# A change to a kernel

A Trainium2 kernel in raw Bass. Each change is traced through the code before it is run; then its result is given, and at the end why.

## The inputs

From the reference program:

~~~python
kernel_name = 'mk_gnn_preln_d4_gnn_r32_41ba97'
~~~

The reference program's inputs, by name, type and shape:

~~~text
x: float32 [3125, 128]
src: int32 [103125]
dst: int32 [103125]
edge_attr_64: float32 [103125, 64]
edge_type_100: int32 [103125]
L0_gnn_msg_w1: float32 [192, 128]
L0_gnn_msg_b1: float32 [128]
L0_gnn_msg_w2: float32 [128, 128]
L0_gnn_msg_b2: float32 [128]
L0_gnn_upd_w1: float32 [256, 128]
L0_gnn_upd_b1: float32 [128]
L0_gnn_upd_w2: float32 [128, 128]
L0_gnn_upd_b2: float32 [128]
L1_gnn_W: float32 [128, 128]
L1_gnn_attn: float32 [256]
L1_gnn_rel_emb: float32 [100, 1]
L2_gnn_W: float32 [128, 128]
L2_gnn_b: float32 [128]
L3_gnn_W_self: float32 [128, 128]
L3_gnn_b_self: float32 [128]
L3_gnn_W_neigh: float32 [128, 128]
L3_gnn_b_neigh: float32 [128]
~~~

## The kernel

This version passes the check below. Parts that the changes do not touch are left out, as marked.

~~~python
from contextlib import ExitStack
import concourse.bass as bass
from concourse import mybir
F32 = mybir.dt.float32
F16 = mybir.dt.float16
BF16 = mybir.dt.bfloat16
I32 = mybir.dt.int32
ALU = mybir.AluOpType
ACT = mybir.ActivationFunctionType
AX = mybir.AxisListType
ds = bass.ds
P = 128
D = 128
N = 3125
NT = -(-N // P)
# ... lines 16 to 18 left out
E = 103125
EC = -(-E // P)
ER = E - (P - 1) * EC
# ... lines 22 to 27 stand in the diff
G = 4
RING = 8
BUFS = 4
SUMS = 4
# ... lines 32 to 38 stand in the diff
BANK = 512
CUTS = [(a, min(a + BANK, NP)) for a in range(0, NP, BANK)]
INTERNAL = "Internal"
def back(i, k, n):
    return (i + (k - n) // RING if (k - n) // RING else i), (k - n) % RING
def loads(nc, engine, ap, top):
    return nc.values_load_multi_w_load_instructions(
        ap, engines=[engine], min_val=0, max_val=top,
        skip_runtime_bounds_check_because="the table counts bins: its values are in range by construction")[1]
class Chain:
    def __init__(self, eng, sem, count=None):
        self.eng, self.sem, self.value = eng, sem, [0] if count is None else count
    def __call__(self, ins):
        ins.then_inc(self.sem, 1)
        self.value[0] += 1
        self.eng.wait_ge(self.sem, self.value[0])
# ... lines 55 to 61 stand in the diff
        def tsb(name, shape, dt=F32):
            return top.enter_context(nc.sbuf_tensor(name, shape, dt))
        def sem(name):
            return top.enter_context(nc.semaphore(name))
        X = tsb("X", [P, NT, D])
        H = tsb("H", [P, NT, D])
# ... lines 68 to 88 left out
        c1col = tsb("c1col", [P, 1])
        wa = tsb("wa", [P, 2])
        b2u = tsb("b2u", [NT, D])
# ... lines 92 to 99 stand in the diff
        chained = [0]
        NQ = -(-NT // 4)
        with ExitStack() as srt:
            def sb(name, shape, dt=F32):
                return srt.enter_context(nc.sbuf_tensor(name, shape, dt))
# ... lines 105 to 113 left out
            identh = sb("identh", [P, P], F16)
            runs = sb("runs", [P, NCH, 4 * NT])
            offs = sb("offs", [P, NT])
# ... lines 117 to 124 stand in the diff
                PW = P - 16
                CLEARED = TT // ZR * 7 // 10
                def fb(name, shape, dt=F32):
                    return ctx.enter_context(nc.sbuf_tensor(name, shape, dt))
                raw = fb("raw", [P, 3, EC], I32)
                hi = fb("hi", [P, 2, EC], I32)
                ohd = fb("ohd", [P, 2, SUB, NT], F16)
                ohs = fb("ohs", [P, 2, SUB, QP], F16)
                wraw = [fb("wraw%d" % k, [P, P]) for k in range(2)]
                wturn = fb("wturn", [P, 2, P])
                b2col = fb("b2col", [P, 1])
                at = fb("at", [P, 2])
                c2bc = fb("c2bc", [P, D])
                dcol = fb("dcol", [P, 3], I32)
                dcolf = fb("dcolf", [P, 3])
                iotam = fb("iotam", [P, 4, QP])
                iotaj = fb("iotaj", [P, 4, QP])
                sums25 = fb("sums25", [P, NT])
                same = fb("same", [P, P])
                before = fb("before", [P, P])
                cnt = fb("cnt", [NT, 8, NT])
                cnti = fb("cnti", [NT, 2, NT], I32)
                table = fb("table", [P, 4, TCOL])
                kidx = fb("kidx", [P, 3, TCOL])
                edges = fb("edges", [P, NT])
                junk = fb("junk", [P, 2 * TCOL])
# ... lines 151 to 158 stand in the diff
                px = ctx.enter_context(nc.psum_tensor("pn_px", [P, 2, BANK], F32))
                wt = ctx.enter_context(nc.psum_tensor("w_tp", [P, 4, P], F32))
                tt = ctx.enter_context(nc.psum_tensor("tb_tp", [TCOL, 4, P], F32))
# ... lines 162 to 172 left out
                s_dv = sem("p_counts_to_pe")
                s_tp = sem("p_counts_from_pe")
                s_bo = sem("p_bounce")
                s_w = sem("p_w_turned")
# ... lines 177 to 179 left out
                s_tc = sem("p_tables_copied")
                s_to = sem("p_tables_out")
                block = ctx.enter_context(nc.Block())
                @block.sync
                def _(sp):
# ... lines 185 to 191 left out
                    with sp.Fori(0, CLEARED) as n:
                        sp.dma_start(zv[ds(n, 1)].squeeze(0), zrow[:].rearrange("p k w -> p (k w)")).then_inc(s_zd, 16)
                @block.scalar
                def _(act):
# ... lines 196 to 207 left out
                    act.dma_start(c2bc[:], c2.partition_broadcast(P)).then_inc(s_ld, 16)
                    with nc.allow_non_contiguous_dma(reason="the attention vector as two columns"):
                        act.dma_start(at[:], attn.rearrange("(a d) -> d a", a=2)).then_inc(s_ld, 16)
                    act.dma_start(relt[:], rel.rearrange("r a -> a r").partition_broadcast(P).rearrange("p a r -> p (a r)")).then_inc(s_ld, 16)
# ... lines 212 to 214 left out
                    for t in range(NT):
                        nc.scalar.activation(H[:, t, :], X[:, t, :], ACT.Relu, bias=nbias[:, t:t + 1],
# ... lines 217 to 225 left out
                    act.wait_ge(s_dv, 3)
                    act.dma_start(rowinc.rearrange("(a b) -> a b", a=NT), cnt[:, 6, :]).then_inc(s_bo, 16)
# ... lines 228 to 236 stand in the diff
                        nc.gpsimd.iota(out, pattern=pattern, base=base, channel_multiplier=step,
                                       allow_small_or_imprecise_dtypes=True).then_inc(s_con, 1)
# ... lines 239 to 248 left out
                    line(dcol[:, 0:1], [[0, 1]], step=1)
# ... lines 250 to 252 left out
                    for k in range(3):
                        line(kidx[:, k, :], [[P, TCOL]], base=k - 1, step=1)
# ... lines 255 to 263 left out
                def _(dve):
                    link = Chain(dve, s_ch)
                    lnk = Chain(dve, s_ln["chain"])
                    def onehots(n):
# ... lines 268 to 273 left out
                        nc.vector.tensor_tensor(ohd[:, n % 2, 0:w, :], iota25[:].unsqueeze(1).to_broadcast([P, w, NT]),
                                                tile[:, 0, c].unsqueeze(2).to_broadcast([P, w, NT]),
                                                ALU.is_equal).then_inc(s_oh, 1)
# ... lines 277 to 301 left out
                    nc.vector.scalar_tensor_tensor(nbias[:], mv[:, :, 0], -1.0, rstd[:],
                                                   ALU.mult, ALU.mult).then_inc(s_ln["stats"], 1)
# ... lines 304 to 318 left out
                    dve.wait_ge(s_w, 2)
# ... lines 320 to 325 left out
                    last.then_inc(s_dv, 1)
                    dve.wait_ge(s_w, 3)
# ... lines 328 to 337 left out
                    nc.vector.tensor_copy(cnt[:, 7, 0:1], cnti[:, 1, 0:1]).then_inc(s_dv, 1)
# ... lines 339 to 343 left out
                    nc.vector.tensor_tensor(cnt[:, 6, NT - 1:NT], cnt[:, 7, 0:1], cnt[:, 7, 1:2], ALU.add).then_inc(s_dv, 1)
                    for g in range(NQ):
# ... lines 346 to 350 left out
                        nc.vector.tensor_tensor(pr[:, g % 2, 0:k, :], v, to[:, :, 0, :], ALU.subtract).then_inc(s_pnc, 1)
                        dve.wait_ge(s_pnc, g + 1)
                        link(nc.vector.tensor_copy(to[:, :, 1, :], pr[:, g % 2, 0:k, :]))
                        nc.vector.tensor_tensor(to[:, :, 2, :], pr[:, g % 2, 0:k, :], to[:, :, 1, :], ALU.subtract)
                    link(nc.vector.memset(PN[:, NT, :, :], 0.0))
                    dve.wait_ge(s_ld, 16 * 19)
                    dve.wait_ge(s_w, 4)
# ... lines 358 to 361 left out
                    nc.vector.tensor_tensor(X[:], X[:], c2bc[:].unsqueeze(1).to_broadcast([P, NT, D]), ALU.add)
                    dve.wait_ge(s_tp, 3)
                    nc.vector.tensor_copy(offs[:], wt[:, 3, 0:NT])
# ... lines 365 to 395 stand in the diff
                        pe.wait_ge(s_ln["copied"], g + 1)
                        if g >= 2:
# ... lines 398 to 423 left out
                    for k in range(2):
                        nc.tensor.transpose(wt[:, k, :], wraw[k][:], ident[:]).then_inc(s_w, 1)
# ... lines 426 to 429 left out
                    nc.tensor.transpose(hist[:, 0, P:2 * P], wl["W1"][:], ident[:]).then_inc(s_w, 1)
                    pe.wait_ge(s_wc, 1)
                    nc.tensor.matmul(hist[:, 1, 0:P], wturn[:, 0, :], wl["u1b"][:], start=True, stop=True)
                    nc.tensor.matmul(hist[:, 1, P:P + 2], wturn[:, 1, :], at[:], start=True, stop=True)
                    nc.tensor.matmul(hist[0:NT, 1, 2 * P:3 * P], b2col[:].to_broadcast([P, NT]), wl["u1b"][:], start=True,
                                     stop=True).then_inc(s_w, 1)
                    pe.wait_ge(s_dv, 1)
                    nc.tensor.matmul(wt[0:NT, 2, 0:NT], sums25[:], runs[:, NCH - 1, 3 * NT:4 * NT], start=True, stop=True).then_inc(s_tp, 1)
                    pe.wait_ge(s_dv, 2)
                    nc.tensor.matmul(wt[0:NT, 2, NT:NT + 1], later[0:NT, 0:NT], cnt[:, 7, 0:1], start=True, stop=True).then_inc(s_tp, 1)
                    pe.wait_ge(s_dv, 3)
                    nc.tensor.matmul(wt[:, 3, 0:NT], before[:], runs[:, NCH - 1, 3 * NT:4 * NT], start=True, stop=False)
                    nc.tensor.matmul(wt[:, 3, 0:NT], same[0:NT, :], cnt[:, 4, :], start=False, stop=True).then_inc(s_tp, 1)
# ... lines 443 to 449 stand in the diff
                def sb2(name, shape, dt=F32):
                    return ctx.enter_context(nc.sbuf_tensor(name, shape, dt))
                def pb2(name, shape, dt=F32):
                    return ctx.enter_context(nc.psum_tensor(name, shape, dt))
# ... lines 454 to 462 left out
                rows = sb2("rows", [P, 2, CH, ROW])
# ... lines 464 to 488 left out
                s_tl = sem("s_tables_in")
# ... lines 490 to 516 left out
                def load(eng, i, b, h):
                    c0 = (i * 2 + h) * CH
                    eav = ea[0:(P - 1) * EC, :].rearrange("(p c) d -> p c d", c=EC)
                    eng.dma_start(ef[0:PW, b, h, :, :], eav[0:PW, ds(c0, CH), :]).then_inc(s_row[b][h], 16)
                    eng.dma_start(ef[PW:P - 1, b, h, :, :], eav[PW:P - 1, ds(c0, CH), :]).then_inc(s_row[b][h], 16)
                def load_last(eng, i, b, h, n):
                    c0 = (P - 1) * EC + (i * 2 + h) * CH
                    eng.dma_start(ef[P - 1:P, b, h, 0:n, :], ea[ds(c0, n), :].unsqueeze(0)).then_inc(s_row[b][h], 16)
                @block.sync
                def _(sp):
                    with sp.Fori(CLEARED, TT // ZR) as n:
                        sp.dma_start(zv[ds(n, 1)].squeeze(0), zrow[:].rearrange("p k w -> p (k w)")).then_inc(s_zd, 16)
                    whole = ER // CH // 2
                    even = whole // 2 * 2
                    with sp.Fori(1, even // 2) as m:
# ... lines 532 to 546 left out
                def _(act):
                    act.wait_ge(s_pad, 1)
                    for b in range(2):
# ... lines 550 to 558 stand in the diff
                        if not first:
                            act.wait_ge(s_lk, n - 1)
                        act.wait_ge(s_tt, n + 1)
# ... lines 562 to 567 left out
                    def indices(i, h, first):
# ... lines 569 to 571 left out
                        act.sem_inc(s_ago, 1)
                        nc.scalar.activation(rows[:, h, :, D:D + 2].rearrange("p c k -> p k c"),
                                             lo[:, :, ds((i * 2 + h) * CH, CH)], ACT.Copy)
                        nc.scalar.activation(rows[:, h, :, D + 2:D + 3].squeeze(2), relc[:, h, :], ACT.Copy).then_inc(s_idx, 1)
                    def step(i, first, final):
                        for q in range(PAIRS):
                            act.wait_ge(s_te, i * PAIRS + q + 1)
                            nc.scalar.activation(eT[:, q % 2, :], pe_t[:, q % 2, 0:P], ACT.Copy).then_inc(s_ce, 1)
                            if not (first and q == 0):
                                projected(*prev(i, q))
                            if q == 0:
                                indices(i, 0, first)
                            if q == MEET:
                                indices(i, 1, first)
                            if q == 2:
                                turned(i, 1, first)
                            if q == MEET + 2 and not final:
                                turned(i + 1, 0, False)
                    turned(0, 0, True)
                    step(0, True, False)
                    with act.Fori(1, BODIES - 1) as i:
# ... lines 593 to 599 stand in the diff
                        n = i * 2 + h
                        c = ds(n * CH, CH)
                        if not first:
                            dve.wait_ge(s_lk, n - 1)
                            dve.wait_ge(s_idx, n - 1)
                            dve.sem_inc(s_dgo, 1)
# ... lines 606 to 608 left out
                        nc.vector.tensor_tensor(ohF[:, h, :, :], iota32[:].unsqueeze(1).to_broadcast([P, CH, QP]),
                                                tile[:, 1, c].unsqueeze(2).to_broadcast([P, CH, QP]), ALU.is_equal)
                        nc.vector.tensor_tensor(ohD[:, h, :, :], iota25[:].unsqueeze(1).to_broadcast([P, CH, NT]),
                                                tile[:, 0, c].unsqueeze(2).to_broadcast([P, CH, NT]), ALU.is_equal)
                        nc.vector.tensor_copy(loc[:, h, :], lo[:, 0, c])
                        for j in range(4):
                            b = slice(QP * j, QP * j + QP)
                            last = nc.vector.tensor_tensor(base[b, h, :, j, :], runs[b, ds(n, 1), :].rearrange("p a (q d) -> p (a q) d", d=NT),
                                                           offs[b, :].unsqueeze(1).to_broadcast([QP, 4, NT]), ALU.add)
# ... lines 618 to 633 left out
                    def places(i, h):
# ... lines 635 to 644 left out
                        nc.vector.tensor_tensor(junkL[:], lk[:, 0:CH * NT].rearrange("p (c d) -> p c d", d=NT), ohD[:, h, :, :],
                                                ALU.mult).then_inc(s_lc, 1)
# ... lines 647 to 649 left out
                        nc.vector.scalar_tensor_tensor(posf[:, h, :], look[:, h, :], -1.0, rank[:, h, :], ALU.add,
                                                       ALU.subtract).then_inc(s_lc, 1)
# ... lines 652 to 675 left out
                def _(pe):
# ... lines 677 to 716 left out
                    def step(i, m, b, first, final):
                        for q in range(PAIRS):
                            if q in (0, MEET):
                                pe.wait_ge(s_row[b][q // MEET], m * 48 + 48)
                                if not (first and q == 0):
                                    project(*prev(i, q), first)
                            nc.tensor.matmul(pe_t[:, q % 2, 0:P], efv[b][:, 2 * q * ED:2 * (q + 1) * ED], ident[:], is_transpose=True,
                                             start=True, stop=True).then_inc(s_te, 1)
                            if q not in (0, MEET):
                                project(*prev(i, q), first)
                            h, r = (0, q) if q < MEET else (1, q - MEET)
                            if not (final and h):
                                to = after(i, h)
                                if r == 1:
                                    turn(*to, False)
                                if r in (1, 2, 3, 4):
                                    bin_rows(*to, r - 1, False)
                                if r == 5:
                                    for part in range(3):
                                        lookups(*to, part, False)
# ... lines 737 to 750 left out
                def _(pool):
                    nc.gpsimd.memset(ef[:], 0.0).then_inc(s_pad, 1)
                    nc.gpsimd.memset(rows[:], 0.0).then_inc(s_pad, 1)
                    pool.wait_ge(s_zd, 16 * (TT // ZR))
                    def step(i):
                        for k in range(K):
                            h, c = k // CH, k % CH
                            if c == 0:
                                pool.wait_ge(s_idx, i * 2 + h + 1)
                                pool.wait_ge(s_pos, i * 2 + h + 1)
                            if c in (0, 4, 8):
                                pool.wait_ge(s_cq, i * PAIRS + NEED[h][c // 4])
                                pool.sem_inc(s_go, 1)
                            pool.indirect_dma_start(
                                sortd, bass.IndirectOffsetOnAxis(ap=posi[:, h, c:c + 1], axis=0),
                                rows[:, h, c, :], None).then_inc(s_sc[h], 16)
                    step(0)
                    with pool.Fori(1, BODIES) as i:
                        step(i)
                    for h in range(2):
                        pool.wait_ge(s_sc[h], 16 * CH * BODIES)
        with ExitStack() as ctx:
            def sb(name, shape, dt=F32):
                return ctx.enter_context(nc.sbuf_tensor(name, shape, dt))
            def pb(name, shape, dt=F32):
                return ctx.enter_context(nc.psum_tensor(name, shape, dt))
            iota16 = sb("iota16", [P, P], BF16)
# ... lines 778 to 791 stand in the diff
            ps = pb("ps", [P, 2, BANK])
            s_sz = sem("e_sums_cleared")
# ... lines 794 to 805 left out
            s_ow = sem("e_weighted_onehots")
            s_m = sem("e_pair_products")
# ... lines 808 to 814 stand in the diff
            GROUPS = LOOPS * RING
            def load(eng, m, r):
                eng.dma_start(rt[:, 2 * r:2 * r + 2, :, :].rearrange("p k j w -> p (k j) w"),
                              sv[ds(m, 1)].squeeze(0)).then_inc(s_rt[r], 16)
            def load_freed(eng, i, k, final):
                if k % 2 == 0 and not (final and k):
# ... lines 821 to 826 left out
                        load(eng, (i + 1) * (RING // 2) + k // 2 - 1, k // 2 - 1)
                    else:
# ... lines 829 to 848 stand in the diff
                    n = i * RING + k
                    pool.wait_ge(s_rt[k // 2], i * 16 + 16)
                    if not (first and k < BUFS):
                        pool.wait_ge(s_sp, n - BUFS + 1)
                        pool.wait_ge(s_o16, n - BUFS + 1)
                    pool.sem_inc(s_go, 1)
                    for j in range(G - 1):
                        last = nc.gpsimd.tensor_scalar(ohs[:, k % BUFS, j, :], iota128[:], rt[:, k, j, D + 1:D + 2], None, ALU.is_equal)
                    last.then_inc(s_os, 1)
                def leaky(i, k, first):
# ... lines 859 to 862 left out
                    pool.sem_inc(s_go, 1)
# ... lines 864 to 882 left out
            def _(act):
# ... lines 884 to 889 left out
                def step(i, k, first, final):
                    n = i * RING + k
                    if not (first and k < 2):
                        act.wait_ge(s_x, n - 1)
                    act.wait_ge(s_td, n + 1)
                    nc.scalar.activation(dT[:, k % 2, :, :], pdt[:, k % 2, 0:G, :], ACT.Copy).then_inc(s_cd, 1)
                    if not (first and k < 1):
                        negative(*back(i, k, 1), first)
                    if not (first and k < BUFS):
                        act.wait_ge(s_m, 2 * (n - BUFS) + 2)
                    act.wait_ge(s_os, n + 1)
                    act.wait_ge(s_o3, n + 1)
                    nc.scalar.activation(ohs16[:, k % BUFS, :, :], ohs[:, k % BUFS, :, :], ACT.Copy).then_inc(s_o16, 1)
                    for j in range(G):
                        last = nc.scalar.activation(ohw[:, k % BUFS, j, :], ohd[:, k % BUFS, j, :], ACT.Copy, scale=rt[:, k, j, D + 2:D + 3])
                    last.then_inc(s_ow, 1)
                    if not (first and k == 0):
                        load_freed(act, i, k, final)
                for k in range(RING):
                    step(0, k, True, False)
                with act.Fori(1, LOOPS - 1) as i:
                    for k in range(RING):
                        step(i, k, False, False)
                for k in range(RING):
                    step(LOOPS - 1, k, False, True)
                negative(LOOPS - 1, RING - 1, False)
            @block.tensor
            def _(pe):
                pe.wait_ge(s_k, 1)
                def turn(i, k, first):
# ... lines 920 to 923 left out
                    for j in range(G):
                        last = nc.tensor.transpose(pdt[:, k % 2, j, :], ohd[:, k % BUFS, j, :], ident16[:])
                    last.then_inc(s_td, 1)
                def tiles(hid_of, pair_of, first):
# ... lines 928 to 934 stand in the diff
                    if pair_of:
                        ip, kp = pair_of
                        m = ip * RING + kp
                        pe.wait_ge(s_ow, m + 1)
                    for j in range(G):
                        if pair_of:
                            q = j // 2
                            if j % 2 == 0 and not (first and kp < 1):
                                pe.wait_ge(s_acc, (m - 1) * G + 2 * q + 2)
                            nc.tensor.matmul(pm[:, q, j % 2, 0:P], ohs16[:, kp % BUFS, j, :], ohd[:, kp % BUFS, j, :], start=True, stop=True)
                            last = nc.tensor.matmul(pm[:, q, j % 2, P:2 * P], ohs[:, kp % BUFS, j, :], ohw[:, kp % BUFS, j, :],
# ... lines 946 to 948 left out
                        if hid_of:
                            for part in range(3):
                                last = nc.tensor.matmul(px[:, kh % 2, j, :], dT[:, kh % 2, j, :],
                                                        PN[:, ds(dt[j], 1), part, :].squeeze(1), start=(part == 0), stop=(part == 2))
# ... lines 953 to 963 left out
                def step(i, k, first):
                    one, two = not (first and k < 1), not (first and k < 2)
                    turn(i, k, first)
                    if one:
                        tiles(back(i, k, 1), back(i, k, 2) if two else None, first)
                    if two:
                        group_sums(*back(i, k, 2), first)
                for k in range(RING):
                    step(0, k, True)
                with pe.Fori(1, LOOPS) as i:
                    for k in range(RING):
                        step(i, k, False)
                tiles((LOOPS - 1, RING - 1), (LOOPS - 1, RING - 2), False)
                group_sums(LOOPS - 1, RING - 2, False)
                tiles(None, (LOOPS - 1, RING - 1), False)
                group_sums(LOOPS - 1, RING - 1, False)
            @block.vector
# ... lines 981 to 988 stand in the diff
                    n = i * RING + k
                    dve.wait_ge(s_rt[k // 2], i * 16 + 16)
                    if not (first and k < BUFS):
                        dve.wait_ge(s_m, 2 * (n - BUFS) + 2)
                    nc.vector.tensor_tensor(ohd[:, k % BUFS, :, :], iota16[:].unsqueeze(1).to_broadcast([P, G, P]),
                                            rt[:, k, :, D:D + 1].to_broadcast([P, G, P]), ALU.is_equal).then_inc(s_od, 1)
                def add(i, k, first):
                    n = i * RING + k
                    dve.wait_ge(s_x, n + 1)
# ... lines 998 to 1018 stand in the diff
                    if not (first and k < 1):
                        dve.wait_ge(s_sa, n)
                    Sv = S[:, ds(st, 1), :].squeeze(1)
                    nc.vector.tensor_tensor(Sv, Sv, ps[:, k % 2, 0:D + 1], ALU.add).then_inc(s_sa, 1)
                def source_onehot(i, k, first):
                    n = i * RING + k
                    dve.wait_ge(s_rt[k // 2], i * 16 + 16)
                    if not (first and k < BUFS):
                        dve.wait_ge(s_sp, n - BUFS + 1)
                    nc.vector.tensor_scalar(ohs[:, k % BUFS, G - 1, :], iota128[:], rt[:, k, G - 1, D + 1:D + 2], None,
                                            ALU.is_equal).then_inc(s_o3, 1)
# ... lines 1030 to 1040 stand in the diff
                        dve.wait_ge(s_sz, 1)
# ... lines 1042 to 1052 stand in the diff
                onehots(0, 1, True)
                source_onehot(0, 0, True)
                for k in range(RING):
                    step(0, k, True, False)
                with dve.Fori(1, LOOPS - 1) as i:
                    for k in range(RING):
                        step(i, k, False, False)
                for k in range(RING):
                    step(LOOPS - 1, k, False, True)
# ... lines 1062 to 1069 stand in the diff
        HALF = [(0, 12), (12, NT)]
        assert HALF[0][1] * P % BANK == 0
        with ExitStack() as lay:
# ... lines 1073 to 1082 left out
            with ExitStack() as ctx:
                def sb(name, shape, dt=F32):
                    return ctx.enter_context(nc.sbuf_tensor(name, shape, dt))
                def pb(name, shape, dt=F32):
                    return ctx.enter_context(nc.psum_tensor(name, shape, dt))
# ... lines 1088 to 1101 left out
                s_tc = sem("u_sums_copied")
# ... lines 1103 to 1118 left out
                s_dv = sem("u_scores_dve")
# ... lines 1120 to 1128 left out
                def _(pool):
                    pool.wait_ge(s_od, 2)
                    for c in range(NC):
                        t = tiles(c)
                        k = len(t)
                        nc.gpsimd.tensor_tensor(ODt[:, t[0]:t[0] + k, :], OD[:].unsqueeze(1).to_broadcast([NT, k, P]),
                                                ident[0:NT, t[0]:t[0] + k].unsqueeze(2).to_broadcast([NT, k, P]),
                                                ALU.mult).then_inc(s_or, 1)
                    nc.gpsimd.memset(MX[:], 0.0)
                @block.tensor
                def _(pe):
                    def turn(c):
                        if c >= 2:
                            pe.wait_ge(s_tc, c - 1)
# ... lines 1143 to 1145 left out
                    def hidden(c):
# ... lines 1147 to 1150 left out
                        pe.wait_ge(s_tc, c + 1)
# ... lines 1152 to 1176 left out
                    nc.tensor.transpose(hp[0:NT, 0:P], S[:, 0:NT, D:D + 1].squeeze(2), ident[:]).then_inc(s_od, 1)
# ... lines 1178 to 1192 left out
                    pe.wait_ge(s_dv, 1)
                    nc.tensor.transpose(hp[0:1, 0:P], m1[:], ident[:]).then_inc(s_pe, 1)
                    pe.wait_ge(s_dv, 2)
                    nc.tensor.matmul(hp[:, P:P + 1], ones[0:1, :], m2[:], start=True, stop=True).then_inc(s_pe, 1)
                @block.scalar
                def _(act):
                    nc.scalar.activation(c02[:], c1col[:], ACT.Copy, scale=0.2).then_inc(s_c, 1)
                    act.wait_ge(s_c, 1)
                    def copy(c):
# ... lines 1202 to 1205 left out
                        nc.scalar.activation(ST[:, c % 2, 0:b - a], tp[:, c % 2, 0:b - a], ACT.Copy).then_inc(s_tc, 1)
# ... lines 1207 to 1238 left out
                def _(dve):
# ... lines 1240 to 1260 left out
                    def scale(c):
# ... lines 1262 to 1266 left out
                        nc.vector.scalar_tensor_tensor(nbias[:, a:b], mv[:, a:b, 0], -1.0, rstd[:, a:b],
                                                       ALU.mult, ALU.mult).then_inc(s_nb, 1)
# ... lines 1269 to 1290 left out
                    nc.vector.tensor_reduce(m1[:], ss[:, 0, :], AX.X, ALU.min).then_inc(s_dv, 1)
                    dve.wait_ge(s_pe, 2)
                    nc.vector.tensor_reduce(m2[:], hp[0:1, 0:P], AX.X, ALU.min).then_inc(s_dv, 1)
# ... lines 1294 to 1296 left out
            with ExitStack() as ctx:
# ... lines 1298 to 1306 left out
                def _(sp):
                    def load(s, r):
                        sp.dma_start(ab[:, r, :, :], arv[0, ds(s, 1), :, :, :].squeeze(0)).then_inc(s_ld[r], 16)
# ... lines 1310 to 1314 left out
                def _(act):
                    def step(i, first):
                        for r in range(R):
                            s = i * R + r
                            act.wait_ge(s_ld[r], i * 16 + 16)
                            for h, (a, b) in enumerate(HALF):
                                if not (first and r == 0):
                                    act.wait_ge(s_mx, s * 2 + h - 1)
                                act.sem_inc(s_ago, 1)
                                nc.scalar.activation(un[:, a:b, :], ab[:, r, a:b, :], ACT.Relu, bias=ss[:, 2, ds(s, 1)],
                                                     scale=-BIG).then_inc(s_un, 1)
# ... lines 1326 to 1329 left out
                def _(dve):
                    def step(s, first):
                        for h, (a, b) in enumerate(HALF):
                            dve.wait_ge(s_un, s * 2 + h + 1)
                            if not first:
                                dve.wait_ge(s_mx, s * 2 + h - 1)
                            nc.vector.scalar_tensor_tensor(MXv[:, a:b, :], un[:, a:b, :], ss[:, 2, ds(s, 1)], MXv[:, a:b, :],
                                                           ALU.subtract, ALU.min).then_inc(s_mx, 1)
# ... lines 1338 to 1343 left out
            with ExitStack() as ctx:
                mc = ctx.enter_context(nc.sbuf_tensor("mc", [P, 3, NT], F32))
                dm = ctx.enter_context(nc.sbuf_tensor("dm", [P, 2 * NT], F32))
                dT = ctx.enter_context(nc.sbuf_tensor("dmT", [2 * NT, P], F32))
# ... lines 1348 to 1370 left out
                def _(dve):
# ... lines 1372 to 1382 left out
                    nc.vector.scalar_tensor_tensor(dm[:, NT:2 * NT], sd[:], 0.01, mc[:, 2, :], ALU.mult,
                                                   ALU.subtract).then_inc(s_m, 1)
                    dve.wait_ge(s_mt, 1)
                    nc.vector.tensor_copy(dT[:], pr[:, 0:P]).then_inc(s_mc, 1)
# ... lines 1387 to 1397 left out
                def _(sp):
                    sp.dma_start(bbc[:], bb2.partition_broadcast(P)).then_inc(s_l, 16)
                    sp.wait_ge(s_l, 16)
                    sp.wait_ge(s_mc, 1)
                    sp.dma_start(nodes_row.rearrange("a (t p) -> (a t) p", p=P), dT[:]).then_inc(s_b, 16)
                    sp.wait_ge(s_b, 16)
                    sp.dma_start(RB[:].rearrange("p a n -> p (a n)"),
                                 nodes_row.rearrange("a n -> (a n)").partition_broadcast(P)).then_inc(s_b, 16)
                    sp.wait_ge(s_b, 32)
            with ExitStack() as ctx:
                def sb(name, shape, dt=F32):
                    return ctx.enter_context(nc.sbuf_tensor(name, shape, dt))
# ... lines 1410 to 1511 left out
                def _(dve):
# ... lines 1513 to 1520 left out
                    def weights(k):
# ... lines 1522 to 1527 left out
                        nc.vector.scalar_tensor_tensor(tmp2[:, k % 2, 0:r, :], ex[:, k % 3, 0:r, :], 2.0, arb[:, k % LOADS, 0, 0:r, :],
                                                       ALU.min, ALU.mult).then_inc(s_wt, 1)
                        dve.wait_ge(s_e, 3 * k + 3)
                        nc.vector.scalar_tensor_tensor(rx[:, k % 2, 0:n, :], ex[:, k % 3, 0:n, :], 2.0, arb[:, k % LOADS, 1, 0:n, :],
                                                       ALU.min, ALU.mult).then_inc(s_wt, 1)
# ... lines 1533 to 1563 left out
                    def scales(h):
# ... lines 1565 to 1567 left out
                        nc.vector.scalar_tensor_tensor(nbias[:, a:b], mv[:, a:b, 0], -1.0, rstd[:, a:b],
                                                       ALU.mult, ALU.mult).then_inc(s_nb, 1)
# ... lines 1570 to 1687 left out
        def gsb(name, shape, dt=F32):
            return gat.enter_context(nc.sbuf_tensor(name, shape, dt))
# ... lines 1690 to 1741 left out
        with ExitStack() as ctx:
            def sb(name, shape, dt=F32):
                return ctx.enter_context(nc.sbuf_tensor(name, shape, dt))
            def pb(name, shape, dt=F32):
                return ctx.enter_context(nc.psum_tensor(name, shape, dt))
# ... lines 1747 to 1817 left out
            def _(dve):
# ... lines 1819 to 1825 left out
                def mish(c):
# ... lines 1827 to 1855 left out
                    nc.vector.scalar_tensor_tensor(nbias[:, t0:t0 + k], mv[:, t0:t0 + k, 0], -1.0, rstd[:, t0:t0 + k],
                                                   ALU.mult, ALU.mult).then_inc(s_nb, 1)
# ... lines 1858 to 1868 left out
        with ExitStack() as ctx:
            def sb(name, shape, dt=F32):
                return ctx.enter_context(nc.sbuf_tensor(name, shape, dt))
            def pb(name, shape, dt=F32):
                return ctx.enter_context(nc.psum_tensor(name, shape, dt))
# ... lines 1874 to 1971 left out
~~~

## The check

Each version is built for the chip and then run in the instruction-level simulator with its race detector on. The run must end, and the outputs must be finite and agree with the reference within bounds. A version can fail by a data race, a semaphore race, a deadlock, NaN or inf, wrong values, a read of memory that it has not written, or a refusal by the build. The simulator fills memory that was never written with NaN and refuses most reads of bytes that still belong to an earlier tile. The race detector takes semaphore waits and drains, with what follows from them, as order. Queue order serves between TensorE's matmuls and transposes, except in the row-tile case below; on another engine it does not order a compute instruction's write after an earlier compute instruction's read, whatever the distance. It also counts as data races, when nothing orders them, two engines on one PSUM bank and 32-partition quadrant, reads included; two matmuls from different row tiles of one tiling mode into one bank and quadrant; and two Pool instructions in which different Q7 cores both read or both write the same 16 partitions, the cores being counted from each operand's start partition. A wait on an engine's compute instruction covers its earlier compute instructions. Most reads of SBUF or PSUM bytes last written under another tensor's name are refused, padding included.

## Change 1, to the kernel above

~~~diff
--- before.py
+++ after.py
@@ -22,6 +22,8 @@
 NREL = 100
 BINS = NT * NT
 ROW = D + 4
+SLOTS2 = 2
+BLANK = SLOTS2 * NT
 CH = 13
 NCH = EC // CH
 assert EC % (2 * CH) == 0
@@ -32,7 +34,6 @@
 LOOPS = ((E + BINS * P) // P + NT * (G - 1)) // G * G // (G * RING)
 TT = LOOPS * RING * G
 TCOL = -(-TT // P)
-DUMMY = NT * P * NT
 QP = 32
 ZR = 8
 EPS = 1e-5
@@ -55,7 +56,7 @@
 def build(nc, x, src, dst, ea, et, w1, b1, w2, b2, u1, c1, u2, c2,
           W1, attn, rel, W2, bb2, Ws, bs, Wn, bn, out):
     sortd = nc.dram_tensor("sorted_rows", [TT * P, ROW], F32, kind=INTERNAL).ap()
-    ar = nc.dram_tensor("count_matrices", [2, (NT + 1) * P * NT, P], F32, kind=INTERNAL).ap()
+    ar = nc.dram_tensor("count_matrices", [2, NT * P * NT, P], F32, kind=INTERNAL).ap()
     rowinc = nc.dram_tensor("row_inc", [BINS], F32, kind=INTERNAL).ap()
     nodes_row = nc.dram_tensor("node_rows", [2, NP], F32, kind=INTERNAL).ap()
     with ExitStack() as top:
@@ -92,8 +93,8 @@
         mid = ExitStack()
         def msb(name, shape, dt=F32):
             return mid.enter_context(nc.sbuf_tensor(name, shape, dt))
-        tilei = msb("tilei", [1, 3, TT], I32)
-        keep = msb("keep", [P, TT])
+        tilei = msb("tilei", [2, 2, TT], I32)
+        ends = msb("ends", [1, NT], I32)
         PN = msb("PN", [P, NT + 1, 3, D], BF16)
         s_ln = {name: sem("ln_" + name) for name in ("stats", "root", "h", "turned", "copied", "chain")}
         s_chain = sem("dve_chain")
@@ -117,8 +118,7 @@
             zrow = sb("zrow", [P, ZR, ROW])
             s_zd = sem("rows_cleared")
             zv = sortd.rearrange("(n p k) w -> n p (k w)", p=P, k=ZR)
-            tilef = nc.dram_tensor("tile_keeps", [TCOL * P], F32, kind=INTERNAL).ap()
-            tiler = nc.dram_tensor("tile_rows", [3, TCOL * P], I32, kind=INTERNAL).ap()
+            tiler = nc.dram_tensor("tile_rows", [4, TCOL * P], I32, kind=INTERNAL).ap()
             with ExitStack() as ctx:
                 SUB = 5 * CH
                 NS = -(-EC // SUB)
@@ -151,8 +151,8 @@
                 junk4 = fb("junk4", [P, 4, BINS], BF16)
                 incb = fb("incb", [P, BINS])
                 pr = fb("pr", [P, 2, 4, D])
-                keepT = fb("keepT", [TCOL, P])
-                rowsT = fb("rowsT", [TCOL, 3, P], I32)
+                rowsT = fb("rowsT", [TCOL, 4, P], I32)
+                sti = fb("sti", [P, 2, TCOL], I32)
                 assert TCOL % 4 == 0
                 hist = ctx.enter_context(nc.psum_tensor("hist", [P, 2, BANK], F32))
                 tp = ctx.enter_context(nc.psum_tensor("ln_tp0", [P, 2, BANK], F32))
@@ -228,9 +228,8 @@
                     act.wait_ge(s_bo, 16)
                     act.dma_start(incb[:], rowinc.partition_broadcast(P)).then_inc(s_bo, 16)
                     act.wait_ge(s_tc, 1)
-                    act.dma_start(tilef.rearrange("(j p) -> j p", p=P), keepT[:]).then_inc(s_to, 16)
                     act.dma_start(tiler.rearrange("k (j p) -> j k p", p=P), rowsT[:]).then_inc(s_to, 16)
-                    act.wait_ge(s_to, 32)
+                    act.wait_ge(s_to, 16)
                 @block.gpsimd
                 def _(pool):
                     def line(out, pattern, base=0, step=0):
@@ -365,31 +364,31 @@
                     dve.wait_ge(s_ld, 16 * 19)
                     link(nc.vector.memset(relt[:, 0:1], 0.0))
                     dve.wait_ge(s_bo, 32)
-                    for k in range(3):
+                    nc.vector.tensor_copy(ends[:], incb[0:1, :].rearrange("p (s d) -> p s d", d=NT)[:, :, NT - 1])
+                    for k in range(2):
                         for j in range(TCOL):
                             ins = nc.vector.tensor_scalar(junk4[:, j % 4, :], incb[:], kidx[:, k, j:j + 1], None, ALU.is_le,
                                                           ALU.add, accum_out=table[:, k, j:j + 1])
                             if j % 4 == 3:
                                 link(ins)
                     link(nc.vector.tensor_tensor(table[:, 0, :], table[:, 0, :], table[:, 1, :], ALU.is_equal))
-                    link(nc.vector.tensor_tensor(table[:, 2, :], table[:, 2, :], table[:, 1, :], ALU.is_equal))
                     for j in range(TCOL):
                         ins = nc.vector.tensor_scalar(junk4[:, 0, j * NT:(j + 1) * NT], edges[:], table[:, 1, j:j + 1], None,
                                                       ALU.is_le, ALU.add, accum_out=table[:, 3, j:j + 1])
                     link(ins)
                     link(nc.vector.scalar_tensor_tensor(table[:, 1, :], table[:, 3, :], -float(NT), table[:, 1, :],
                                                         ALU.mult, ALU.add))
-                    link(nc.vector.scalar_tensor_tensor(junk[:, 0:TCOL], table[:, 3, :], float(P * NT), table[:, 1, :],
+                    link(nc.vector.tensor_copy(sti[:, 0, :], table[:, 3, :]))
+                    link(nc.vector.tensor_single_scalar(sti[:, 1, :], sti[:, 0, :], SLOTS2 - 1, ALU.bitwise_and))
+                    link(nc.vector.tensor_copy(junk[:, 0:TCOL], sti[:, 1, :]))
+                    link(nc.vector.scalar_tensor_tensor(table[:, 2, :], junk[:, 0:TCOL], float(NT), table[:, 1, :],
                                                         ALU.mult, ALU.add))
-                    link(nc.vector.tensor_single_scalar(dcol[:, 1:2], dcol[:, 0:1], SUMS * G - 1, ALU.bitwise_and))
-                    link(nc.vector.tensor_scalar(dcolf[:, 1:2], dcol[:, 1:2], float(DUMMY), None, ALU.add))
-                    link(nc.vector.tensor_scalar(junk[:, TCOL:2 * TCOL], junk[:, 0:TCOL], dcolf[:, 1:2], -1.0,
-                                                 ALU.subtract, ALU.mult))
-                    link(nc.vector.tensor_tensor(junk[:, TCOL:2 * TCOL], junk[:, TCOL:2 * TCOL], table[:, 2, :], ALU.mult))
-                    nc.vector.tensor_tensor(table[:, 2, :], junk[:, 0:TCOL], junk[:, TCOL:2 * TCOL], ALU.add).then_inc(s_dv, 1)
+                    link(nc.vector.tensor_scalar(junk[:, TCOL:2 * TCOL], table[:, 2, :], float(-BLANK), None, ALU.add))
+                    link(nc.vector.tensor_tensor(junk[:, TCOL:2 * TCOL], junk[:, TCOL:2 * TCOL], table[:, 0, :], ALU.mult))
+                    nc.vector.tensor_scalar(table[:, 0, :], junk[:, TCOL:2 * TCOL], float(BLANK), None,
+                                            ALU.add).then_inc(s_dv, 1)
                     dve.wait_ge(s_tp, 4)
-                    nc.vector.tensor_copy(keepT[:], tt[:, 0, :])
-                    nc.vector.tensor_copy(rowsT[:], tt[:, 1:4, :]).then_inc(s_tc, 1)
+                    nc.vector.tensor_copy(rowsT[:], tt[:]).then_inc(s_tc, 1)
                 @block.tensor
                 def _(pe):
                     def project(g):
@@ -443,7 +442,7 @@
                     for g in range(2, NQ):
                         project(g)
                     pe.wait_ge(s_dv, 4)
-                    for k, row in enumerate((0, 1, 3, 2)):
+                    for k, row in enumerate((2, 0, 1, 3)):
                         last = nc.tensor.transpose(tt[:, k, :], table[:, row, :], ident[:])
                     last.then_inc(s_tp, 1)
             with ExitStack() as ctx:
@@ -550,9 +549,8 @@
                         for h in range(2):
                             load(act, b, b, h)
                             load_last(act, b, b, h, CH)
-                    act.dma_start(keep[:], tilef[0:TT].partition_broadcast(P)).then_inc(s_tl, 16)
-                    for k in range(3):
-                        act.dma_start(tilei[:, k, :], tiler[k:k + 1, 0:TT]).then_inc(s_tl, 16)
+                    for k in range(2):
+                        act.dma_start(tilei[k:k + 1, :, :], tiler[2 * k:2 * k + 2, 0:TT].unsqueeze(0)).then_inc(s_tl, 16)
                     act.wait_ge(s_pad, 2)
                     def turned(i, h, first):
                         n = i * 2 + h
@@ -593,7 +591,7 @@
                         step(i, False, False)
                     step(BODIES - 1, False, True)
                     projected(BODIES - 1, PAIRS - 1)
-                    act.wait_ge(s_tl, 64)
+                    act.wait_ge(s_tl, 32)
                 @block.vector
                 def _(dve):
                     def begin(i, h, first):
@@ -778,14 +776,15 @@
             ident16 = sb("ident16", [P, P], BF16)
             rt = sb("rt", [P, RING, G, ROW])
             ohd = sb("ohd_e", [P, BUFS, G, P], BF16)
-            ohw = sb("ohw_e", [P, BUFS, G, P])
+            spare = H[:].rearrange("p t d -> p (t d)")
+            ohw = spare[:, 0:BUFS * G * P].rearrange("p (b j c) -> p b j c", b=BUFS, j=G)
             ohs = sb("ohs_e", [P, BUFS, G, P])
             ohs16 = sb("ohs16_e", [P, BUFS, G, P], BF16)
-            dT = sb("dT", [P, 2, G, P], BF16)
+            dT = spare[:, BUFS * G * P:(BUFS + 1) * G * P].bitcast(BF16).rearrange("p (b j c) -> p b j c", b=2, j=G)
             pre = sb("pre_e", [P, 2, G, P])
             excess = sb("excess", [P, 2, G, P])
             hid = sb("hid", [P, 2, G, D + 1])
-            acc = sb("acc", [P, SUMS, G, 2 * P])
+            strips = sb("strips", [P, 2, BLANK + 1, P])
             pdt = pb("pdt", [P, 2, 2 * G, P], BF16)
             px = pb("px", [P, 2, G, P])
             pm = pb("pm", [P, 2, 2, 2 * P])
@@ -808,7 +807,7 @@
             s_acc = sem("e_accumulated")
             s_sp = sem("e_group_sums")
             s_sa = sem("e_sums_added")
-            s_w = [sem("e_written%d" % p) for p in range(SUMS)]
+            s_w = sem("e_strips_written")
             s_go = sem("e_pool_passed")
             block = ctx.enter_context(nc.Block())
             sv = sortd.rearrange("(m j p) w -> m p j w", p=P, j=2 * G)
@@ -829,20 +828,17 @@
                         load(eng, i * (RING // 2) + RING // 2 - 1, RING // 2 - 1)
             @block.sync
             def _(sp):
-                def step(i, k):
-                    n = i * RING + k
-                    rows = loads(nc, mybir.EngineType.SP, tilei[0:1, 2, ds(n * G, G)], DUMMY + SUMS * G - 1)
-                    for j in range(G):
-                        sp.wait_ge(s_acc, n * G + j + 1)
-                        sp.dma_start(ar[:, ds(rows[j], P, NT), :].rearrange("a p c -> p a c"),
-                                     acc[:, k % SUMS, j, :].rearrange("p (a c) -> p a c", a=2)).then_inc(s_w[k % SUMS], 16)
+                strip = ar.rearrange("a (s p q) c -> s p a (q c)", p=P, q=NT)
                 for r in range(RING // 2):
                     load(sp, r, r)
-                with sp.Fori(0, LOOPS) as i:
-                    for k in range(RING):
-                        step(i, k)
-                for p in range(SUMS):
-                    sp.wait_ge(s_w[p], 16 * G * (LOOPS * RING // SUMS))
+                for s in range(NT):
+                    o = s % SLOTS2 * NT
+                    done = sp.value_load(ends[0:1, s:s + 1], min_val=1, max_val=TT)
+                    if s:
+                        sp.wait_ge(s_w, 16 * s + 32)
+                    sp.wait_ge(s_acc, done)
+                    sp.dma_start(strip[s], strips[:, :, o:o + NT, :].rearrange("p a q c -> p a (q c)")).then_inc(s_w, 16)
+                sp.wait_ge(s_w, 16 * NT + 32)
             @block.gpsimd
             def _(pool):
                 def onehots(i, k, first):
@@ -928,7 +924,7 @@
                     if hid_of:
                         ih, kh = hid_of
                         nh = ih * RING + kh
-                        dt = loads(nc, mybir.EngineType.PE, tilei[0:1, 0, ds(nh * G, G)], NT)
+                        dt = loads(nc, mybir.EngineType.PE, tilei[1:2, 0, ds(nh * G, G)], NT)
                         pe.wait_ge(s_cd, nh + 1)
                         if not (first and kh < 2):
                             pe.wait_ge(s_pre, nh - 1)
@@ -981,8 +977,10 @@
             def _(dve):
                 nc.vector.tensor_copy(iota16[:], iota128[:])
                 nc.vector.tensor_copy(ident16[:], ident[:])
-                nc.vector.memset(acc[:], 0.0)
+                nc.vector.memset(strips[:, :, BLANK:BLANK + 1, :], 0.0)
+                nc.vector.memset(strips[:, :, 0:1, :], 0.0)
                 nc.vector.memset(hid[:], 1.0)
+                dve.sem_inc(s_w, 32)
                 dve.drain().then_inc(s_k, 1)
                 dve.wait_ge(s_k, 1)
                 def onehots(i, k, first):
@@ -998,21 +996,21 @@
                     if not (first and k < 2):
                         dve.wait_ge(s_g, n - 1)
                     nc.vector.tensor_tensor(pre[:, k % 2, :, :], px[:, k % 2, :, :], rt[:, k, :, 0:D], ALU.add).then_inc(s_pre, 1)
-                def collect(i, k, first, j):
+                def collect(i, k, first, j, at):
                     n = i * RING + k
                     if j % 2 == 0:
                         dve.wait_ge(s_m, 2 * n + j // 2 + 1)
-                    if j == 0 and not (first and k < SUMS):
-                        dve.wait_ge(s_w[k % SUMS], (i * (RING // SUMS) + k // SUMS) * (16 * G))
                     if not (first and k < 1 and j < 1):
                         dve.wait_ge(s_acc, n * G + j)
-                    at = n * G + j
-                    before = acc[:, k % SUMS, j - 1, :] if j else acc[:, (k - 1) % SUMS, G - 1, :]
-                    nc.vector.scalar_tensor_tensor(acc[:, k % SUMS, j, :], before,
-                                                   keep[:, at:at + 1] if isinstance(at, int) else keep[:, ds(at, 1)],
-                                                   pm[:, j // 2, j % 2, :], ALU.mult, ALU.add).then_inc(s_acc, 1)
+                    nc.vector.tensor_tensor(strips[:, :, ds(at[j], 1), :].squeeze(2), strips[:, :, ds(at[G + j], 1), :].squeeze(2),
+                                            pm[:, j // 2, j % 2, :].rearrange("p (a c) -> p a c", a=2), ALU.add).then_inc(s_acc, 1)
+                def columns(i, k):
+                    n = i * RING + k
+                    at = loads(nc, mybir.EngineType.DVE, tilei[0:1, :, ds(n * G, G)], BLANK)
+                    dve.wait_ge(s_w, dve.value_load(tilei[1:2, 1, ds(n * G, 1)], min_val=0, max_val=NT) * 16 + 16)
+                    return at
                 def place(i, k):
-                    return loads(nc, mybir.EngineType.DVE, tilei[0:1, 1, ds((i * RING + k) * G, 1)], NT)[0]
+                    return loads(nc, mybir.EngineType.DVE, tilei[1:2, 1, ds((i * RING + k) * G, 1)], NT)[0]
                 def sums(i, k, first, st):
                     n = i * RING + k
                     dve.wait_ge(s_sp, n + 1)
@@ -1030,11 +1028,12 @@
                 def step(i, k, first, final):
                     one, two, three = (not (first and k < n) for n in (1, 2, 3))
                     if two:
-                        collect(*back(i, k, 2), first, 0)
+                        at = columns(*back(i, k, 2))
+                        collect(*back(i, k, 2), first, 0, at)
                     if not (final and k == RING - 1):
                         source_onehot(*back(i, k, -1), first and k + 1 < RING)
                     if two:
-                        collect(*back(i, k, 2), first, 1)
+                        collect(*back(i, k, 2), first, 1, at)
                     if one:
                         add(*back(i, k, 1), first)
                     if first and k == 3:
@@ -1042,11 +1041,11 @@
                     if three:
                         st = place(*back(i, k, 3))
                     if two:
-                        collect(*back(i, k, 2), first, 2)
+                        collect(*back(i, k, 2), first, 2, at)
                     if not (final and k >= RING - 2):
                         onehots(*back(i, k, -2), first and k + 2 < RING)
                     if two:
-                        collect(*back(i, k, 2), first, 3)
+                        collect(*back(i, k, 2), first, 3, at)
                     if three:
                         sums(*back(i, k, 3), first, st)
                 onehots(0, 0, True)
@@ -1062,8 +1061,9 @@
                 add(LOOPS - 1, RING - 1, False)
                 sums(LOOPS - 1, RING - 3, False, place(LOOPS - 1, RING - 3))
                 for k in (RING - 2, RING - 1):
+                    at = columns(LOOPS - 1, k)
                     for j in range(G):
-                        collect(LOOPS - 1, k, False, j)
+                        collect(LOOPS - 1, k, False, j, at)
                     sums(LOOPS - 1, k, False, place(LOOPS - 1, k))
         mid.close()
         arv = ar.rearrange("a (s p q) c -> a s p q c", p=P, q=NT)
~~~

### Trace

1. Hunks in order.
- Constants: SLOTS2 = 2, BLANK = 50 added, DUMMY removed; `ar` loses its extra strip.
- `tilei` becomes [2, 2, TT], `ends` [1, 25] is new, `keep` and `tilef` go, `tiler` has 4 rows.
- `rowsT` has 4 rows, `sti` is new; one DMA instead of two on s_to.
- The DVE table arithmetic and the PE transpose order (2, 0, 1, 3) change; the tilei loads count 32 on s_tl.
- Edge phase: `ohw` and `dT` become views of H, `strips` [P, 2, 51, P] replaces `acc`, and one s_w replaces four.
- SP stores whole strips; `collect` adds into a column chosen by register; `columns` loads registers and waits on s_w.

2. Sizes. LOOPS: 183125 // 128 = 1430, plus 75 = 1505, rounded to 1504, // 32 = 47. TT = 1504 and TCOL = 12. `strips` takes 2·51·128·4 = 52224 bytes per partition. Freed: acc 16384, ohw 8192, dT 2048, keep 6016, tilei 18048 − 12032 = 6016. Net growth is about 13.7 KB. The other live tensors are partly left out, so the total cannot be formed. Visible large ones (X, H, PN, rt, tilei, strips, the one-hots) come to about 155 KB, against the roughly 208 KiB that the Trainium skill's SBUF page gives as usable. No overflow is shown.

3. Table meaning. `kidx[p,k,j]` = 128j + p + k − 1. Row 1 counts ends ≤ t, so it is the bin of tile t; row 0 is the bin of t − 1. Equality gives 1 within a bin. The k = 2 row was needed only for the dropped last-of-bin test, and row 2 is now rewritten before any read. The loop's 12 columns end on j = 11, with 11 % 4 == 3, so the last batch is linked.
Row 3 is the strip st, and row 1 becomes d = bin − 25·st. `sti` gets st, then st & 1; row 2 = (st & 1)·25 + d. Row 0 = (col − 50)·same + 50, which is col inside a bin and 50 at its first tile. Every read follows a linked write, and the last write carries s_dv, the fourth increment that PE awaits. Integer and with an int32 output has the form of the old dcol line; all values are small integers.

4. First tile. Is its source written? At t = 0, row 0 counts ends ≤ −1, giving 0, and row 1 also gives 0 if the first bin has a tile. So same = 1 and the source is column 0, not 50. `nc.vector.memset(strips[:, :, 0:1, :], 0.0)` writes exactly that column, before the drain and the s_k wait. The suspicion closes there.

5. Table route. `tt` is [12, 4, 128], written by four transposes of rows 2, 0, 1, 3; `rowsT` copies it after s_tp 4. `tiler` rows are col, source, d, st. The loads put rows 0 and 1 in partition 0 of tilei and rows 2 and 3 in partition 1. PE takes d from `tilei[1:2, 0, ...]`; `place` takes st from `tilei[1:2, 1, ...]`; `columns` takes col and source from partition 0. The shapes agree: [1, 2, 1504] on both sides. s_tl: two DMAs make 32. s_to: one makes 16.
`loads` over `[1, 2, 4]` yields eight values used as at[j] and at[G + j]. Row-major order is what this needs; the helper's own body does not appear here.

6. `ends`. `incb[0:1]` viewed as (s d) at d = 24 gives [1, 25], the inclusive tile count at each strip's end, read after `s_bo` reaches 32. Its copy has no increment of its own, but the later rowsT copy on DVE increments s_tc, which ACT awaits, and that covers earlier DVE instructions. The SP read comes in a later block. Groups of four share one strip: `place` already takes one st per group, and the constant NT·(G−1) pays for the padding.

7. s_w arithmetic. DVE adds 32, then DMA s adds 16. DVE, before a group of strip st, waits for 16·st + 16.
- st = 0 needs 16 and st = 1 needs 32, both met by the initial 32.
- st = 2 needs 48, so DMA 0 is complete; slot 0 is reusable.
- st = 24 needs 400 = 32 + 16·23, DMAs 0 to 22; slot 0 was last read by DMA 22.
- Tail tiles: bin 625, st = 25, d = 0, column 25 in slot 1. The wait is 416, DMAs 0 to 23; slot 1 was last read by DMA 23. DMA 24 reads slot 0, so the tail does not touch it.
Could partial increments of two DMAs fill a wait? SP waits `16 * s + 32` before DMA s, so all earlier ones are complete and only one is in flight. That closes the shared-semaphore hazard described in the Trainium skill's DMA page. Its rule that a DMA semaphore start at 0 is not kept literally, as s_w starts at 32. But every wait adds that 32, and DMA 0 follows `sp.wait_ge(s_acc, done)`, whose increments come after the sem_inc on DVE. So increments and waits are ordered.

8. Deadlock. DVE in strip st waits only for DMA st − 2. That DMA needs s_acc ≥ ends[st − 2], which earlier collects have already posted, and DMA st − 3, likewise. SP issues its four rt loads first and then only strip stores; ACT carries the later loads. The final SP wait is 16·25 + 32 = 432, exactly reachable. No cycle.

9. `collect`. Output [P, 2, P] at column at[j]; input 0 the same shape at at[G+j]; input 1 is pm's 256 columns split in two. Only one input is PSUM, as the PSUM page requires. In place, source and destination coincide exactly; otherwise they are different columns. The chain wait `s_acc ≥ n*G + j` orders each add after the previous one. PE's reuse wait on s_acc for pm is unchanged, and the count is still one per tile. `at` is loaded before the four collects, also in the tail loop.

10. Store. `strip[s]` is p a (q c), destination row s·3200 + p·25 + q, which matches the old layout of st·P·NT + p·NT + d. The source is columns o to o + 24. Is every column written in its strip? A bin with no tile would leave a column unset, and the old store would have left its DRAM row unwritten too; with about 165 edges per full bin, and about 28 expected in the corner bin (53 by 53 nodes), a bin without edges is unlikely for random edges, and whether it would have no tile is not shown here. The bins' tile counts come from left-out lines.

11. H views. H has 3200 floats per partition. ohw uses 0 to 2047, dT 2048 to 2559, bitcast to 1024 bf16 = 2·4·128. They do not overlap, and ACT writes both before PE reads them (s_ow, s_cd). The name of the bytes is H throughout. Is the old H needed afterwards? X holds the residual with c2 added, and H was turned and copied for the projections in the earlier block. A later read of the old H does not appear in the printed lines; the update block's operands are partly left out. This stays a remainder of doubt.

12. Weighing. The riskiest new access is DVE writing a strip slot that a store may still read; `dve.wait_ge(s_w, ... * 16 + 16)` closes it for every st including 25. The first-tile read is closed by the column 0 memset. What remains is outside the printed lines: total space, H's later use and the eight-value load. No fault is found, so the forecast is a pass.

Verdict before the run: it passes the check (chance of passing: 77 in 100).

### Result

The version passed the check. It also gave the right result on a Trainium2 chip.

## Why change 1 passed

A near version failed with a semaphore race:

~~~text
SemaphoreRace: DVE (I-13954) waits for semaphore $175 e_strips_written >= 48, which can be met by SP (I-3540) (incremented it to 48) and also by SP (I-3551) (incremented it to 64): on hardware the wait may pass after either.
~~~

From that version to this one:

~~~diff
--- before.py
+++ after.py
@@ -835,4 +835,6 @@
                     o = s % SLOTS2 * NT
                     done = sp.value_load(ends[0:1, s:s + 1], min_val=1, max_val=TT)
+                    if s:
+                        sp.wait_ge(s_w, 16 * s + 32)
                     sp.wait_ge(s_acc, done)
                     sp.dma_start(strip[s], strips[:, :, o:o + NT, :].rearrange("p a q c -> p a (q c)")).then_inc(s_w, 16)
~~~

The weak place is reuse of the two strip slots under one semaphore. `e_strips_written` starts at 32 from `dve.sem_inc(s_w, 32)`, and each strip DMA adds 16. Before writing strip st, `columns` waits for 16·st + 16: for st = 2 that is 48, so the DMA of strip 0 must have finished reading its slot. `sp.wait_ge(s_w, 16 * s + 32)`, under `if s:`, holds DMA 1 until the value is 48, DMA 2 until 64, and so on, so only one strip DMA is in flight.

The near version lacked exactly those two lines. Its message gives a DVE wait for 48 that one SP instruction (to 48) or another (to 64) can meet; likely these are the DMAs of strips 0 and 1. DMA 1's `s_acc` wait says nothing of DMA 0's completion. The Trainium skill's DMA page states the rule: a DMA's 16 increments come from engines that finish independently, so two DMAs in flight on one semaphore can fill a wait before the earlier has landed. Whether the near version corrupts data on a chip was not run.

The first tile also holds: its source is column 0, cleared before the drain. Both the simulator and the chip gave the right result.

The trace in hindsight. The forecast was right, and step 7 decided it by finding that SP's wait leaves one strip DMA in flight.

Step 2, "about 155 KB": the tensors it names come to about 143 KB; only with `pre`, `excess` and `hid` do they reach 155. Step 7, "every wait adds that 32": false only as worded; the DVE wait is `* 16 + 16`, which still allows for the 32, as 32 + 16·(st − 1). Step 10, "about 165 edges per full bin": 165 is 103125 / 625, the mean; a full bin expects about 173 under uniform edges. Its "about 28" for the corner is about 30. Step 12 says the DVE wait "closes it for every st": false alone, since the near version had it and raced.

The result settles, for this input, the space, the order of the eight loaded values, the later use of H and the empty-bin doubt. Steps 2, 10 and 11 rested partly on left-out lines, and step 5 on a helper whose own body does not appear.

To carry over. When several DMAs from one engine share a semaphore that guards buffer reuse and the reuser's wait counts only some of them, check that each one it does not count starts only after the full counts of those it does, or after that wait; the reuser's own wait alone is then not enough.
